# A change to a kernel

A Trainium2 kernel in raw Bass. Each change is traced through the code before it is run; then its result is given, and at the end why.

## The inputs

The reference program's inputs, by name, type and shape:

~~~text
x: float32 [16, 256, 256]
ctx_1024: float32 [16, 256, 256]
g_xattn: float32 [1]
g_ffn: float32 [1]
L0_xattn_W_kv: float32 [512, 256]
L0_xattn_b_kv: float32 [512]
L0_xattn_W_out: float32 [256, 256]
L0_xattn_b_out: float32 [256]
L0_ffn_gate_w: float32 [8, 256]
L0_ffn_w1: float32 [8, 256, 1024]
L0_ffn_w2: float32 [8, 1024, 256]
~~~

## The kernel

This version passes the check below. Parts that the changes do not touch are left out, as marked.

~~~python
from contextlib import ExitStack
import concourse.bass as bass
from concourse import mybir
def flamingo_gated_block_kernel(nc, x, ctx_in, g_xattn, g_ffn, W_kv, b_kv, W_out, b_out, gate_w, w1, w2, out):
    fp32 = mybir.dt.float32
    bf16 = mybir.dt.bfloat16
    f32r = mybir.dt.float32r
    ALU = mybir.AluOpType
    ACT = mybir.ActivationFunctionType
    AX = mybir.AxisListType
    B, T, D = x.shape
    E, _, F = w1.shape
    P = 128
    H = 16
    DK = D // H
    CAP = 2 * T // E
    G = 4
    BG = B // G
    J = T // P
    TG = BG * J
    DC = D // P
    FC = F // P
    EP = E // 2
    HK, HC = 10, 11
    HP = H - min(HK, HC)
    BV = 2
    NR = TG + 2
    EPS = 1e-5
# ... lines 29 to 32 left out
    x2_d = nc.dram_tensor("x2_scratch", [B * J, P, D], fp32).ap()
    Q = 4
    FQ = F // Q
    w1_q = w1.rearrange("e (c p) (q f) -> e q p c f", p=P, q=Q)
    w1x_d = nc.dram_tensor("w1_parts", [E * Q, P, 2, DC, FQ], fp32).ap()
    w2_d = w2.rearrange("e (f p) d -> e p f d", p=P)
    es = ExitStack()
    with es:
        def sb(name, shape, dt=fp32):
            return es.enter_context(nc.sbuf_tensor(name, shape, dt))
        def sb_overlaid(first, second):
            with nc.sbuf_tensor(*first) as one:
                pass
            return one, sb(*second)
        def sem(name):
            return es.enter_context(nc.semaphore(name))
        def sems(name, k):
            return [sem(f"{name}{i}") for i in range(k)]
        ident = sb("ident", [P, P])
        minus_ident = sb("minus_ident", [P, P], f32r)
# ... lines 53 to 59 left out
        woT = sb("woT", [P, DC, D])
        gwT = sb("gwT", [P, DC, E])
        bias_b = sb("bias_b", [3, 3 * D], bf16)
        xt = sb("xt", [P, 4, D])
        ct = sb("ct", [P, 2, D])
        ctT = sb("ctT", [P, DC, P])
        q = sb("q", [P, 2, D])
        kvs = sb("kvs", [P, 2, 2 * D])
        hp1, prod_v = sb_overlaid(("hp1", [P, max(HK, HC) * DK * DK], f32r), ("prod_v", [P, max(HK, HC) * DK * DK], fp32))
        prod_p = sb("prod_p", [P, HP * DK * DK])
        wrow = prod_v[:, 0:6 * D].rearrange("p (a c) -> p a c", c=D)
        bias_row = prod_v[0:1, 6 * D:9 * D]
        gwrow = prod_v[0:E, 9 * D:10 * D]
        bias_pc = prod_p[0:1, :].bitcast(bf16)[:, 0:9 * D].rearrange("o (k n) -> o k n", k=3)
        tree_a = sb("tree_a", [P, HP * DK * 8])
        tree_b = sb("tree_b", [P, HP * DK * 4])
        tree_c = sb("tree_c", [P, HP * DK * 2])
        S = sb("S", [P, H * DK])
        Sc = sb("Sc", [P, H * DK])
        mx = sb("mx", [P, H])
        Ex = sb("Ex", [P, H * DK])
        den = sb("den", [P, H])
        rden = sb("rden", [P, H])
        co = sb("co", [P, D])
        con = sb("con", [P, D])
        coT = sb("coT", [P, DC, P])
        x2 = sb("x2", [P, 2, D])
        st1 = sb("st1", [P, 6])
        st2 = sb("st2", [P, 6])
        mv = sb("mv", [P, 2, 2])
        ve = sb("ve", [P, 2])
        rs = sb("rs", [P, 2])
        xn = sb("xn", [P, 2, D])
        xnh = sb("xnh", [P, TG, D], f32r)
        xnl = sb("xnl", [P, TG, D], f32r)
        xnT = sb("xnT", [P, DC, P])
        lg = sb("lg", [P, J, BG, E])
        lgs = sb("lgs", [P, J, BG, E])
        gmx = sb("gmx", [P, J * BG])
        pe_ = sb("pe_", [P, J, BG, E])
        gsum = sb("gsum", [P, J * BG])
        grec = sb("grec", [P, J * BG])
        pr = sb("pr", [P, J, BG, E])
        work, mask, cum = (prod_v[0:BG * E, T * k:T * (k + 1)] for k in range(3))
        top8 = sb("top8", [BG * E, 8])
        spare = sb("spare", [P, 1])
        posm = sb("posm", [P, T])
        posT = sb("posT", [P, J, BG, E])
        Sel, hT = sb_overlaid(("Sel", [P, BG, J, E, CAP], f32r), ("hT", [P, 2, FC, BG * CAP], fp32))
        xin = sb("xin", [P, 2, DC, E, BG, CAP], f32r)
        GT = sb("GT", [P, BG, EP, T])
        w1in, w1s = sb_overlaid(("w1in", [P, Q, 2, DC, FQ], fp32), ("w1s", [P, Q, 2, DC, FQ], f32r))
        w2l, w2s = sb_overlaid(("w2l", [P, 2, FC, D], f32r), ("w2s", [P, 2, FC, D], fp32))
        w2h = xnh
        hh = [xnl[:, :, :], hp1[:, 0:FC * BG * CAP].rearrange("p (f n) -> p f n", f=FC)]
        hl = Sel[:, :, :, :, :].rearrange("p (x y) j e s -> p x (y j e s)", x=2).rearrange("p x (f n) -> p x f n", f=FC)
        ys = sb("ys", [P, 2, 2, D])
        Y = sb("Y", [P, BG, EP, D])
        Gs = Y[:, :, :, :].rearrange("p b e t -> p b (e t)").rearrange("p b (j e s) -> p b j e s", j=J, e=E)
        w1raw = Y
        xr = sb("xr", [P, 4, D])
        bank = [es.enter_context(nc.psum_tensor(f"bank{i}", [P, 512], fp32)) for i in range(8)]
        KV, S0, S1, HB, YB = bank[0:2], bank[2], bank[3], bank[4:6], bank[6:8]
        XB = HB + [S1]
        CB = HB + YB
        rest_loaded = sem("rest_loaded")
        setup_loaded, setup_b, gates_loaded, gates_tanh = sem("setup_loaded"), sem("setup_b"), sem("gates_loaded"), sem("gates_tanh")
        ident_ready, consts_ready = sem("ident_ready"), sem("consts_ready")
        setup_t, setup_ev = sem("setup_t"), sem("setup_ev")
        bias_rows, bias_step, bias_moved = sem("bias_rows"), sem("bias_step"), sem("bias_moved")
        mv_set, grec_ready = sem("mv_set"), sem("grec_ready")
        x_loaded, c_loaded = sems("x_loaded", 4), sems("c_loaded", 2)
        ctT_psum, ctT_ready, kv_psum, kvs_ready = sem("ctT_psum"), sem("ctT_ready"), sem("kv_psum"), sem("kvs_ready")
        st_x, st_x2, mv_ready, ve_ready, rs_ready = sem("st_x"), sem("st_x2"), sem("mv_ready"), sem("ve_ready"), sem("rs_ready")
        q_ready, xn_ready = sem("q_ready"), sem("xn_ready")
        xnh_ready, xnl_ready = sem("xnh_ready"), sem("xnl_ready")
        prodv_s, prodp_s, tree_s = sem("prodv_s"), sem("prodp_s"), sem("tree_s")
        Sv_done, Sp_done, mx_done, Sc_ready, E_ready, den_done, rden_done = (
            sem("Sv_done"), sem("Sp_done"), sem("mx_done"), sem("Sc_ready"), sem("E_ready"), sem("den_done"), sem("rden_done"))
        cov_done, cop_done, con_ready = sem("cov_done"), sem("cop_done"), sem("con_ready")
        coT_psum, coT_ready, wo_psum, x2_ready, x2_stored = (
            sem("coT_psum"), sem("coT_ready"), sem("wo_psum"), sem("x2_ready"), sems("x2_stored", 2))
        xnT_psum, xnT_ready, lg_psum, lg_ready = sem("xnT_psum"), sem("xnT_ready"), sem("lg_psum"), sem("lg_ready")
        gstep, gexp_ready, pr_ready, prT_psum, work_ready, found8, removed8, mask_ready, cum_ready, posm_ready = (
            sem("gstep"), sem("gexp_ready"), sem("pr_ready"), sem("prT_psum"), sem("work_ready"), sem("found8"),
            sem("removed8"), sem("mask_ready"), sem("cum_ready"), sem("posm_ready"))
        posT_psum, posT_ready, sel_ready = sem("posT_psum"), sem("posT_ready"), sem("sel_ready")
        w2h_ready, w2l_ready, hh_ready, hl_ready = sem("w2h_ready"), sem("w2l_ready"), sem("hh_ready"), sem("hl_ready")
        gs_ready, gsv_ready = sem("gs_ready"), sem("gsv_ready")
        gt_psum, gt_ready, xin_psum, xin_ready = sem("gt_psum"), sem("gt_ready"), sem("xin_psum"), sem("xin_ready")
        w1_loaded, w2_loaded = sems("w1_loaded", Q), sems("w2_loaded", 2)
        raw_loaded, high_made, low_psum, low_made, parts_stored = (
            sems("raw_loaded", Q), sem("high_made"), sem("low_psum"), sem("low_made"), sems("parts_stored", Q))
        minus_ready, w1_ready = sem("minus_ready"), sem("w1_ready")
        h_psum, h_ready, y_psum, y_ready = sem("h_psum"), sem("h_ready"), sem("y_psum"), sem("y_ready")
        y_moved = [sems("y_moved_even", 2), sems("y_moved_odd", 2)]
        comb_psum, fin_ready = sem("comb_psum"), sem("fin_ready")
        xr_loaded, out_stored = sems("xr_loaded", 4), sems("out_stored", 4)
        out_done = sem("out_done")
        block = es.enter_context(nc.Block())
        @block.sync
        def _(sp):
            def load_x(g, i):
                t = g * TG + i
                if not (isinstance(g, int) and g == 0 and i < 4):
                    sp.wait_ge(x2_ready, t - 3)
                sp.dma_start(xt[:, i % 4, :], x_t[bass.ds(t, 1)].rearrange("o p c -> p (o c)")).then_inc(x_loaded[i % 4], 16)
            def load_c(g, i):
                t = g * TG + i
                if not (isinstance(g, int) and g == 0 and i < 2):
                    sp.wait_ge(ctT_psum, t - 1)
                sp.dma_start(ct[:, i % 2, :], c_t[bass.ds(t, 1)].rearrange("o p c -> p (o c)")).then_inc(c_loaded[i % 2], 16)
            def store_x2(g, i, known=False):
                t = g * TG + i
                if not known:
                    sp.wait_ge(x2_ready, t + 1)
                sp.dma_start(x2_d[bass.ds(t, 1)].rearrange("o p c -> p (o c)"), x2[:, i % 2, :]).then_inc(x2_stored[i % 2], 16)
            def load_w1(g, e, k):
                if not (isinstance(g, int) and g == 0 and e == 0):
                    sp.wait_ge(h_psum, Q * (g * E + e - 1) + k + 1)
                sp.dma_start(w1in[:, k], w1x_d[Q * (e % E) + k]).then_inc(w1_loaded[k], 16)
            def load_raw(e, k):
                if e > 0:
                    sp.wait_ge(low_psum, Q * (e - 1) + k + 1)
                sp.dma_start(w1raw[:, k, 0:DC, :], w1_q[e, k]).then_inc(raw_loaded[k], 16)
            def store_parts(e, k):
                sp.wait_ge(low_made, Q * e + k + 1)
                sp.dma_start(w1x_d[Q * e + k], w1s[:, k].bitcast(fp32)).then_inc(parts_stored[k], 16)
            def load_w2(g, e):
                if not (isinstance(g, int) and g == 0 and e < 2):
                    sp.wait_ge(y_psum, 2 * (g * E + e - 1))
                sp.dma_start(w2s[:, e % 2, :, :], w2_d[e % E]).then_inc(w2_loaded[e % 2], 16)
            def move_y(g, e):
                n = g * E + e
                sp.wait_ge(y_ready, 2 * n + 2)
                for beta in range(2):
                    rows = slice(CAP * (e % 2), CAP * (e % 2) + CAP)
                    sp.dma_start(Y[rows, beta:BG:2, e // 2, :], ys[CAP * beta:CAP * beta + CAP, e % 2, :, :]).then_inc(y_moved[e % 2][beta], 16)
            def load_xr(g, i):
                if i >= 4:
                    sp.wait_ge(out_stored[i % 4], 16 * (g + 1))
                sp.dma_start(xr[:, i % 4, :], x2_d[bass.ds(g * TG + i, 1)].rearrange("o p c -> p (o c)")).then_inc(xr_loaded[i % 4], 16)
            def finish(g):
                for i in range(TG):
                    store_out(g, i)
                    if i + 4 < TG:
                        load_xr(g, i + 4)
                sp.wait_ge(out_done, 16 * (TG - 4) * (g + 1))
            def store_out(g, i):
                t = g * TG + i
                sp.wait_ge(fin_ready, t + 1)
                sp.dma_start(o_t[bass.ds(t, 1)].rearrange("o p c -> p (o c)"), xr[:, i % 4, :]).then_inc(out_stored[i] if i < 4 else out_done, 16)
            sp.dma_start(con[0:1, 0:D], b_kv.rearrange("(o a n) -> o a n", o=1, a=2)[:, 0, :]).then_inc(setup_b, 16)
            sp.dma_start(co[0:1, 0:D], b_kv.rearrange("(o a n) -> o a n", o=1, a=2)[:, 1, :]).then_inc(setup_b, 16)
            sp.dma_start(bias_row[0:1, 2 * D:3 * D], b_out.rearrange("(o n) -> o n", o=1)).then_inc(setup_b, 16)
            sp.dma_start(ct[:, 0, :], c_t[0]).then_inc(c_loaded[0], 16)
            for a in range(DC):
                sp.dma_start(wrow[:, 4 + a, :], W_out[P * a:P * (a + 1), :]).then_inc(rest_loaded, 16)
            sp.dma_start(gwrow[:, :], gate_w).then_inc(rest_loaded, 16)
            sp.dma_start(xt[:, 0, :], x_t[0]).then_inc(x_loaded[0], 16)
            sp.dma_start(gates[:, 0:1], g_xattn.rearrange("(a n) -> a n", a=1).broadcast_to([P, 1])).then_inc(gates_loaded, 16)
            sp.dma_start(gates[:, 1:2], g_ffn.rearrange("(a n) -> a n", a=1).broadcast_to([P, 1])).then_inc(gates_loaded, 16)
            load_x(0, 1)
            load_c(0, 1)
            sp.wait_ge(bias_step, 5)
            for k in range(3):
                sp.dma_start(bias_b[k:k + 1, :], bias_pc[0:1, k, :]).then_inc(bias_moved, 16)
            load_x(0, 2)
            for k in range(Q):
                load_raw(0, k)
            for e in range(2):
                load_w2(0, e)
            def slot_loads(g, i):
                if i + 3 < TG:
                    load_x(g, i + 3)
                if i + 2 < TG:
                    load_c(g, i + 2)
            for i in range(TG):
                slot_loads(0, i)
                for k in range(Q):
                    store_parts(i, k)
                    if i + 1 < E:
                        load_raw(i + 1, k)
                if i > 0:
                    store_x2(0, i - 1)
            for stored in parts_stored:
                sp.wait_ge(stored, 16 * E)
# ... lines 247 to 282 left out
        def _(pool):
# ... lines 284 to 297 left out
            def rsqrt(n):
                pool.wait_ge(ve_ready, n + 1)
                pool.tensor_tensor(rs[:, :], ve[:, :], neg_half[:, :], ALU.pow).then_inc(rs_ready, 1)
# ... lines 301 to 316 left out
            def low_xn(g, i):
                pool.wait_ge(xnh_ready, g * TG + i + 1)
                pool.tensor_tensor(xnl[:, i, :], xn[:, i % 2, :], xnh[:, i, :].bitcast(fp32), ALU.subtract).then_inc(xnl_ready, 1)
            def attention(g):
                for i in range(TG):
                    tile_of(g, i)
                    if i > 0:
                        low_xn(g, i - 1)
                rsqrt(NR * g + TG + 1)
                low_xn(g, TG - 1)
            def gated_selection(g):
                for b in range(BG - BV):
                    pool.wait_ge(sel_ready, g * BG + b + 1)
                    for j in range(J):
                        ins = pool.tensor_tensor(Gs[:, b, j], Sel[:, b, j].bitcast(fp32), pr[:, j, b, :].unsqueeze(2).broadcast_to([P, E, CAP]), ALU.mult)
                    ins.then_inc(gs_ready, 1)
            pool.iota(iota1[:, :], pattern=[[1, CAP]], base=1, channel_multiplier=0,
                      allow_small_or_imprecise_dtypes=True).then_inc(consts_ready, 1)
# ... lines 335 to 339 left out
            pool.wait_ge(ident_ready, 2)
            pool.tensor_scalar(minus_ident[:, :], ident[:, :], -1.0, None, ALU.mult).then_inc(minus_ready, 1)
            pool.wait_ge(consts_ready, 2)
            rsqrt(0)
# ... lines 344 to 350 left out
        def _(dve):
            def first(g, i=0):
                return isinstance(g, int) and g == 0 and i == 0
            def wait_apart(sem, value):
                dve.wait_ge(sem, value)
                dve.memset(spare[:, :], 0.0)
            def products(heads, in0, in1, dst, n, done):
                full = [P, heads, DK, DK]
                in0, in1 = in0.unsqueeze(1).broadcast_to(full), in1.unsqueeze(2).broadcast_to(full)
                pv = prod_v[:, 0:heads * DK * DK].rearrange("p (h a b) -> p h a b", a=DK, b=DK)
                dve.tensor_tensor(pv, in0, in1, ALU.mult).then_inc(prodv_s, 1)
                dve.wait_ge(prodv_s, n + 1)
                dve.tensor_reduce(dst, prod_v[:, 0:heads * DK * DK].rearrange("p (r b) -> p r b", b=DK), axis=AX.X, op=ALU.add).then_inc(done, 1)
# ... lines 364 to 379 left out
            def make_q(g, i):
                dve.tensor_scalar(q[:, i % 2, :], xt[:, i % 4, :], mv[:, 0, 0:1], rs[:, 0:1], ALU.subtract, ALU.mult).then_inc(q_ready, 1)
            def make_xn(g, i):
                if i == 0:
                    dve.wait_ge(xin_psum, 2 * DC * BG * g)
                dve.tensor_scalar(xn[:, i % 2, :], x2[:, i % 2, :], mv[:, 1, 0:1], rs[:, 1:2], ALU.subtract, ALU.mult).then_inc(xn_ready, 1)
            def residual(g, i):
                t = g * TG + i
                dve.wait_ge(wo_psum, t + 1)
                if not (isinstance(g, int) and g == 0 and i < 2):
                    dve.wait_ge(x2_stored[i % 2], 16 * (g * (TG // 2) + i // 2))
                dve.scalar_tensor_tensor(x2[:, i % 2, :], S0[:, 0:D], tanh_g[:, 0:1], xt[:, i % 4, :],
                                         ALU.mult, ALU.add).then_inc(x2_ready, 1)
# ... lines 393 to 433 left out
            def first_q(g):
                dve.wait_ge(rs_ready, NR * g + 1)
                make_q(g, 0)
            def end_attention(g):
                residual(g, TG - 1)
                stats(g, None, TG - 1)
                dve.wait_ge(rs_ready, NR * g + NR)
                make_xn(g, TG - 1)
# ... lines 442 to 475 left out
            def last_sum(g, i):
                dve.wait_ge(comb_psum, g * TG + i + 1)
                dve.wait_ge(xr_loaded[i % 4], 16 * (g * (TG // 4) + i // 4) + 16)
                dve.scalar_tensor_tensor(xr[:, i % 4, :], CB[i % 4][:, 0:D], tanh_g[:, 1:2], xr[:, i % 4, :],
                                         ALU.mult, ALU.add).then_inc(fin_ready, 1)
            def selection(g, gl):
# ... lines 482 to 485 left out
                for b in range(BG):
# ... lines 487 to 489 left out
                    for j in range(J):
                        ins = dve.tensor_tensor(Sel[:, b, j], iota1[:, :].unsqueeze(1).broadcast_to([P, E, CAP]),
                                                posT[:, j, b, :].unsqueeze(2).broadcast_to([P, E, CAP]), ALU.is_equal)
                    ins.then_inc(sel_ready, 1)
                if gl is not None:
                    last_sum(gl, 6)
                    last_sum(gl, 7)
            def gated_selection(g):
                dve.wait_ge(sel_ready, BG * (g + 1))
                for b in range(BG - BV, BG):
                    for j in range(J):
                        ins = dve.tensor_tensor(Gs[:, b, j], Sel[:, b, j].bitcast(fp32), pr[:, j, b, :].unsqueeze(2).broadcast_to([P, E, CAP]), ALU.mult)
                    ins.then_inc(gsv_ready, 1)
            def take_GT(g):
                for b in range(BG):
                    for j in range(J):
                        dve.wait_ge(gt_psum, J * (g * BG + b) + j + 1)
                        dve.tensor_copy(GT[:, b, :, P * j:P * (j + 1)], YB[j][:, :].rearrange("p (e t) -> p e t", e=EP)).then_inc(gt_ready, 1)
# ... lines 508 to 524 left out
                            dve.wait_ge(hh_ready, Q * e + k + 1)
                            dve.tensor_tensor(hl[:, e % 2, fs, :], hT[:, e % 2, fs, :], hh[e % 2][:, fs, :].bitcast(fp32), ALU.subtract).then_inc(hl_ready, 1)
            dve.memset(ones_f[:, :], 1.0).then_inc(consts_ready, 1)
            dve.memset(ones_b[:, :], 1.0).then_inc(consts_ready, 1)
            dve.memset(posm[:, :], 0.0).then_inc(consts_ready, 1)
            dve.wait_ge(setup_b, 3 * 16)
            for half, row in enumerate((con, co)):
                src = row[0:1, 0:D].rearrange("o (t d two) -> o two t d", d=DK, two=2)
                hk = H // 2
                dve.tensor_copy(bias_row[0:1, D // 2 * half:D // 2 * (half + 1)].rearrange("o (t d) -> o t d", d=DK), src[:, 0])
                dve.tensor_copy(bias_row[0:1, D:2 * D].rearrange("o (d t) -> o t d", t=H)[:, hk * half:hk * (half + 1), :], src[:, 1]).then_inc(bias_rows, 1)
            dve.wait_ge(bias_rows, 2)
            for k in range(3):
                dve.tensor_copy(bias_pc[0:1, k, :], bias_row[0:1, :]).then_inc(bias_step, 1)
                dve.wait_ge(bias_step, 2 * k + 1)
                if k < 2:
                    dve.tensor_tensor(bias_row[0:1, :], bias_row[0:1, :], bias_pc[0:1, k, :], ALU.subtract).then_inc(bias_step, 1)
                    dve.wait_ge(bias_step, 2 * k + 2)
            dve.memset(mv[:, 1, :], 1.0).then_inc(mv_set, 1)
            dve.wait_ge(mv_set, 1)
            stats(0, 0, None)
            first_q(0)
            dve.wait_ge(gates_tanh, 1)
            for i in range(TG):
                tile_of(0, i)
            end_attention(0)
            gate_softmax(0)
            choose_tokens(0, None)
            selection(0, None)
            with dve.Fori(0, G - 1) as g:
                stats(g + 1, 0, None)
                gated_selection(g)
                first_q(g + 1)
                for i in range(TG):
                    tile_of(g + 1, i)
                end_attention(g + 1)
                gate_softmax(g + 1)
                choose_tokens(g + 1, g)
                selection(g + 1, g)
            gated_selection(G - 1)
            take_GT(G - 1)
            split_experts(G - 1)
            for i in range(TG):
                last_sum(G - 1, i)
        @block.scalar
        def _(act):
            def copy(dst, src, done):
                act.activation(dst, src, ACT.Copy).then_inc(done, 1)
            def take_ctT(g, i):
                act.wait_ge(ctT_psum, g * TG + i + 1)
                copy(ctT[:, :, :].rearrange("p c t -> p (c t)"), S0[:, 0:D], ctT_ready)
            def take_kv(g, i):
                t = g * TG + i
                act.wait_ge(kv_psum, t + 1)
                if not (isinstance(g, int) and g == 0 and i < 2):
                    act.wait_ge(cop_done, t - 1)
                copy(kvs[:, i % 2, :], KV[i % 2][:, :], kvs_ready)
            def exponentials(g, i):
                t = g * TG + i
                act.wait_ge(Sc_ready, t + 1)
                if not (isinstance(g, int) and g == 0 and i == 0):
                    act.wait_ge(cov_done, t)
                    act.wait_ge(cop_done, t)
                act.activation(Ex[:, :], Sc[:, :], ACT.Exp, scale=DK ** -0.5).then_inc(E_ready, 1)
            def take_coT(g, i):
                act.wait_ge(coT_psum, g * TG + i + 1)
                copy(coT[:, :, :].rearrange("p c t -> p (c t)"), S1[:, 0:D], coT_ready)
            def round_xn(g, i):
                act.wait_ge(xn_ready, g * TG + i + 1)
                copy(xnh[:, i, :], xn[:, i % 2, :], xnh_ready)
            def take_xnT(g, i):
                act.wait_ge(xnT_psum, g * TG + i + 1)
                copy(xnT[:, :, :].rearrange("p c t -> p (c t)"), S1[:, 0:D], xnT_ready)
            def take_logits(g, i):
                act.wait_ge(lg_psum, g * TG + i + 1)
                copy(lg[:, i % J, i // J, :], S1[:, D:D + E], lg_ready)
            def gelu(g, e, k):
                act.wait_ge(h_psum, Q * (g * E + e) + k + 1)
                if e < 2 and k == 0:
                    act.wait_ge(gs_ready, (BG - BV) * (g + 1))
                    act.wait_ge(gsv_ready, BV * (g + 1))
                act.activation(hT[:, e % 2, 2 * k:2 * k + 2, :].rearrange("p f n -> p (f n)"), HB[k % 2][:, :], ACT.Gelu).then_inc(h_ready, 1)
            def take_y(g, e, pair):
                n = g * E + e
                act.wait_ge(y_psum, 2 * n + pair + 1)
                if e >= 2:
                    for beta in range(2):
                        act.wait_ge(y_moved[e % 2][beta], 16 * (g * (E // 2) + e // 2))
                copy(ys[:, e % 2, pair, :], YB[pair][:, 0:D], y_ready)
            def take_xin(g, b):
                for m in range(2 * DC):
                    act.wait_ge(xin_psum, 2 * DC * (g * BG + b) + m + 1)
                    copy(xin[:, m // DC, m % DC, :, b, :], XB[(2 * DC * b + m) % 3][:, :].rearrange("p (e s) -> p e s", e=E), xin_ready)
            def type_w1(g, e, k):
                n = g * E + e
                act.wait_ge(w1_loaded[k], 16 * (n + 1))
                copy(w1s[:, k], w1in[:, k], w1_ready)
            def make_high(e, k):
                act.wait_ge(raw_loaded[k], 16 * (e + 1))
                if e > 0:
                    act.wait_ge(parts_stored[k], 16 * e)
                copy(w1s[:, k, 0], w1raw[:, k, 0:DC, :], high_made)
            def take_low(e, k):
                act.wait_ge(low_psum, Q * e + k + 1)
                copy(w1s[:, k, 1], CB[k][:, :].rearrange("p (c f) -> p c f", c=DC), low_made)
            def split_w1(e, ks):
                for k in ks:
                    make_high(e, k)
                for k in ks:
                    take_low(e, k)
            def take_GT(g, b):
                for j in range(J):
                    act.wait_ge(gt_psum, J * (g * BG + b) + j + 1)
                    copy(GT[:, b, :, P * j:P * (j + 1)], YB[j][:, :].rearrange("p (e t) -> p e t", e=EP), gt_ready)
            def begin_experts(g):
                for b in range(BG):
                    take_xin(g, b)
                    if b > 0 and not isinstance(g, int):
                        take_GT(g, b - 1)
            def gate_exp(g):
                act.wait_ge(gstep, 3 * g + 2)
                act.activation(pe_[:, :, :, :].rearrange("p j b e -> p (j b e)"),
                               lgs[:, :, :, :].rearrange("p j b e -> p (j b e)"), ACT.Exp).then_inc(gexp_ready, 1)
            def slots(ga, gf):
                for s in range(TG):
                    if ga is not None and s + 1 < TG:
                        take_ctT(ga, s + 1)
                    if gf is not None and s == 0:
                        type_w1(gf, 0, 2)
                        type_w1(gf, 0, 3)
                        if ga is not None:
                            exponentials(ga, 0)
                    if gf is not None:
                        gelu(gf, s, 0)
                        gelu(gf, s, 1)
                        if s == 0 and ga is not None:
                            take_GT(gf, BG - 1)
                        if s > 0:
                            type_w1(gf, s, 2)
                    if ga is not None and s > 0:
                        take_coT(ga, s - 1)
                    if ga is not None and s + 1 < TG:
                        take_kv(ga, s + 1)
                    if gf is not None and s > 0:
                        type_w1(gf, s, 3)
                    if gf is None:
                        split_w1(s, (0, 1))
                    if ga is not None and (gf is None or s > 0):
                        exponentials(ga, s)
                    if gf is None:
                        split_w1(s, (2, 3))
                    if ga is not None and s > 0:
                        round_xn(ga, s - 1)
                    if gf is not None and s > 0:
                        take_y(gf, s - 1, 0)
                    if gf is not None:
                        gelu(gf, s, 2)
                        gelu(gf, s, 3)
                        if ga is not None or s + 1 < E:
                            type_w1(gf, s + 1, 0)
                    if ga is not None and s > 0:
                        take_xnT(ga, s - 1)
                    if gf is not None and s > 0:
                        take_y(gf, s - 1, 1)
                    if ga is not None and s > 0:
                        take_logits(ga, s - 1)
                    if gf is not None and (ga is not None or s + 1 < E):
                        type_w1(gf, s + 1, 1)
                if ga is not None:
                    take_coT(ga, TG - 1)
                if gf is not None:
                    take_y(gf, E - 1, 0)
                if ga is not None:
                    round_xn(ga, TG - 1)
                    take_xnT(ga, TG - 1)
                    take_logits(ga, TG - 1)
                    gate_exp(ga)
                if gf is not None:
                    take_y(gf, E - 1, 1)
            def first_loads(g):
                for i in range(2):
                    act.dma_start(ct[:, i, :], c_t[bass.ds(g * TG + i, 1)].rearrange("o p c -> p (o c)")).then_inc(c_loaded[i], 16)
                for i in range(3):
                    act.dma_start(xt[:, i, :], x_t[bass.ds(g * TG + i, 1)].rearrange("o p c -> p (o c)")).then_inc(x_loaded[i], 16)
            for a in range(DC):
                rows = W_kv[2 * P * a:2 * P * (a + 1), :].rearrange("(n two) c -> two n c", two=2)
                for kv in range(2):
                    act.dma_start(wrow[:, 2 * kv + a, :], rows[kv]).then_inc(setup_loaded, 16)
            take_ctT(0, 0)
            for c in range(DC):
                act.wait_ge(setup_t, c + 1)
                src = bank[4 + 2 * c]
                act.activation(wkvT[:, c, 0:D], src[:, 0:D], ACT.Copy)
                act.activation(wkvT[:, c, D:2 * D].rearrange("p (d t) -> p t d", t=H),
                               src[:, D:2 * D].rearrange("p (t d) -> p t d", d=DK), ACT.Copy).then_inc(setup_ev, 1)
            for c in range(DC):
                act.wait_ge(setup_t, DC + c + 1)
                src = bank[5 + 2 * c]
                act.activation(woT[:, c, :], src[:, 0:D], ACT.Copy)
                act.activation(gwT[:, c, :], src[:, D:D + E], ACT.Copy).then_inc(setup_ev, 1)
            act.wait_ge(gates_loaded, 2 * 16)
            act.activation(tanh_g[:, :], gates[:, :], ACT.Tanh).then_inc(gates_tanh, 1)
            take_kv(0, 0)
            slots(0, None)
            for k in range(2):
                type_w1(0, 0, k)
            with act.Fori(0, G - 1) as g:
                first_loads(g + 1)
                take_ctT(g + 1, 0)
                take_kv(g + 1, 0)
                begin_experts(g)
                slots(g + 1, g)
            begin_experts(G - 1)
            slots(None, G - 1)
        @block.tensor
        def _(pe):
            def transposes(dst, src, n):
                for c in range(n):
                    ins = pe.transpose(dst[:, P * c:P * (c + 1)], src[:, P * c:P * (c + 1)], ident[:, :])
                return ins
            def ctx_transposes(g, i):
                t = g * TG + i
                pe.wait_ge(c_loaded[i % 2], 16 * (g * (TG // 2) + i // 2) + 16)
                if i == 0 and not isinstance(g, int):
                    pe.wait_ge(posT_ready, g)
                transposes(S0, ct[:, i % 2, :], DC).then_inc(ctT_psum, 1)
            def project_kv(g, i):
                t = g * TG + i
                pe.wait_ge(ctT_ready, t + 1)
                if not (isinstance(g, int) and g == 0 and i < 2):
                    pe.wait_ge(cov_done, t - 1)
                for c in range(DC):
                    pe.matmul(KV[i % 2][:, :], ctT[:, c, :], wkvT[:, c, :], start=(c == 0), stop=False)
                if isinstance(g, int) and i == 0:
                    pe.wait_ge(bias_moved, 3 * 16)
                pe.matmul(KV[i % 2][:, :], ones_b[:, :], bias_b[:, 0:2 * D], start=False, stop=True).then_inc(kv_psum, 1)
            def co_transposes(g, i):
                t = g * TG + i
                pe.wait_ge(con_ready, t + 1)
                if i == 0 and not isinstance(g, int):
                    pe.wait_ge(work_ready, g)
                if i > 0:
                    pe.wait_ge(lg_ready, t)
                transposes(S1, con[:, :], DC).then_inc(coT_psum, 1)
            def project_out(g, i):
                pe.wait_ge(coT_ready, g * TG + i + 1)
                for c in range(DC):
                    pe.matmul(S0[:, 0:D], coT[:, c, :], woT[:, c, :], start=(c == 0), stop=False)
                pe.matmul(S0[:, 0:D], ones_b[:, :], bias_b[:, 2 * D:3 * D], start=False, stop=True).then_inc(wo_psum, 1)
            def xn_transposes(g, i):
                pe.wait_ge(xn_ready, g * TG + i + 1)
                transposes(S1, xn[:, i % 2, :], DC).then_inc(xnT_psum, 1)
            def logits(g, i):
                pe.wait_ge(xnT_ready, g * TG + i + 1)
                for c in range(DC):
                    ins = pe.matmul(S1[:, D:D + E], xnT[:, c, :], gwT[:, c, :], start=(c == 0), stop=(c == DC - 1))
                ins.then_inc(lg_psum, 1)
            def hidden(g, e, k):
                n = g * E + e
                pe.wait_ge(w1_ready, Q * n + k + 1)
                if e == 0 and k < 2:
                    pe.wait_ge(xin_ready, 2 * DC * BG * (g + 1))
                else:
                    pe.wait_ge(h_ready, 4 * n + k - 1)
                terms = [(c, w, x_) for c in range(DC) for w, x_ in ((0, 0), (0, 1), (1, 0))]
                for f in range(2):
                    for m, (c, w, x_) in enumerate(terms):
                        ins = pe.matmul(HB[k % 2][:, D * f:D * (f + 1)], w1s[:, k, w, c, P * f:P * (f + 1)],
                                        xin[:, x_, c, e, :, :].rearrange("p b s -> p (b s)"), start=(m == 0), stop=(m == len(terms) - 1))
                ins.then_inc(h_psum, 1)
            def outputs(g, e, pair):
                n = g * E + e
                last = isinstance(g, int)
                if pair == 0 and not last:
                    pe.wait_ge(w2_loaded[e % 2], 16 * (g * (E // 2) + e // 2) + 16)
                    pe.wait_ge(h_ready, 4 * n + 4)
                if pair == 0 and last:
                    pe.wait_ge(hl_ready, Q * (e + 1))
                if e == 0:
                    pe.wait_ge(gt_ready, J * BG * (g + 1))
                else:
                    pe.wait_ge(y_ready, 2 * (n - 1) + pair + 1)
                cols = slice(P * pair, P * (pair + 1))
                for f in range(FC):
                    if not last:
                        ins = pe.matmul(YB[pair][:, 0:D], hT[:, e % 2, f, cols], w2s[:, e % 2, f, :],
                                        start=(f == 0), stop=(f == FC - 1))
                        continue
                    if pair == 0 and f % (FC // 2) == 0:
                        pe.wait_ge(w2l_ready, 2 * e + f // (FC // 2) + 1)
                    pe.matmul(YB[pair][:, 0:D], hh[e % 2][:, f, cols], w2h[:, f, :], start=(f == 0), stop=False)
                    pe.matmul(YB[pair][:, 0:D], hh[e % 2][:, f, cols], w2l[:, e % 2, f, :], start=False, stop=False)
                    ins = pe.matmul(YB[pair][:, 0:D], hl[:, e % 2, f, cols], w2h[:, f, :], start=False, stop=(f == FC - 1))
                ins.then_inc(y_psum, 1)
            def gather(g, b):
                n = g * BG + b
                if b == 0:
                    pe.wait_ge(xnl_ready, TG * (g + 1))
                pe.wait_ge(sel_ready, g * BG + max(b, 2) + 1)
                for m in range(2 * DC):
                    if b > 0 or m >= 3:
                        pe.wait_ge(xin_ready, 2 * DC * n + m - 2)
                    part, c = (xnh, xnl)[m // DC], m % DC
                    for j in range(J):
                        ins = pe.matmul(XB[(2 * DC * b + m) % 3][:, :], part[:, J * b + j, P * c:P * (c + 1)],
                                        Sel[:, b, j, :, :].rearrange("p e s -> p (e s)"), start=(j == 0), stop=(j == J - 1))
                    ins.then_inc(xin_psum, 1)
            def gate_transposes(g, b):
                n = g * BG + b
                if b == 0:
                    pe.wait_ge(gsv_ready, BV * g + 1)
                if b < BG - BV:
                    pe.wait_ge(gs_ready, (BG - BV) * g + b + 1)
                else:
                    pe.wait_ge(gsv_ready, BV * g + b - (BG - BV) + 1)
                for j in range(J):
                    if b > 0:
                        pe.wait_ge(gt_ready, J * (n - 1) + j + 1)
                    transposes(YB[j], Gs[:, b, j, :, :].rearrange("p e s -> p (e s)"), EP).then_inc(gt_psum, 1)
            def begin_experts(g):
                for b in range(BG):
                    gather(g, b)
                    if b > 0:
                        gate_transposes(g, b - 1)
            def combine(g, i, pairs=range(EP)):
                b, j = i // J, i % J
                if i == 0:
                    for moved in y_moved[0] + y_moved[1]:
                        pe.wait_ge(moved, 16 * ((E // 2) * g + pairs[-1] + 1))
                if i == 2:
                    pe.wait_ge(y_ready, 2 * E * (g + 1))
                if i >= 4:
                    pe.wait_ge(fin_ready, TG * g + i - 3)
                for ep in pairs:
                    ins = pe.matmul(CB[i % 4][:, 0:D], GT[:, b, ep, P * j:P * (j + 1)], Y[:, b, ep, :],
                                    start=(ep == 0), stop=(ep == EP - 1))
                if ep == EP - 1:
                    ins.then_inc(comb_psum, 1)
            def low_part(e, k):
                pe.wait_ge(high_made, Q * e + k + 1)
                if e > 0:
                    pe.wait_ge(low_made, Q * (e - 1) + k + 1)
                pe.matmul(CB[k][:, :], ident[:, :], w1raw[:, k, 0:DC, :].rearrange("p c f -> p (c f)"), start=True, stop=False)
                pe.matmul(CB[k][:, :], minus_ident[:, :], w1s[:, k, 0].rearrange("p c f -> p (c f)"),
                          start=False, stop=True).then_inc(low_psum, 1)
            def begin_combine(g):
                for i in range(2):
                    combine(g, i, range(0, EP - 1))
                for i in range(2):
                    combine(g, i, range(EP - 1, EP))
            def slots(ga, gf):
                for s in range(TG):
                    if ga is not None and s + 1 < TG:
                        ctx_transposes(ga, s + 1)
                    if gf is not None:
                        hidden(gf, s, 0)
                        hidden(gf, s, 1)
                        if s == 0:
                            gate_transposes(gf, BG - 1)
                    if ga is not None and s > 0:
                        co_transposes(ga, s - 1)
                    if ga is not None and s + 1 < TG:
                        project_kv(ga, s + 1)
                    if ga is not None and s > 0:
                        project_out(ga, s - 1)
                    if gf is None:
                        for k in range(Q):
                            low_part(s, k)
                    if gf is not None and s > 0:
                        outputs(gf, s - 1, 0)
                    if gf is not None:
                        hidden(gf, s, 2)
                        hidden(gf, s, 3)
                    if ga is not None and s > 0:
                        xn_transposes(ga, s - 1)
                    if gf is not None and s > 0:
                        outputs(gf, s - 1, 1)
                    if ga is not None and s > 0:
                        logits(ga, s - 1)
            def end_attention(g, gf):
# ... lines 905 to 913 left out
                for j in range(J):
                    ins = pe.transpose(S1[0:BG * E, P * j:P * (j + 1)], pr[:, j, :, :].rearrange("p b e -> p (b e)"), ident[:, :])
                ins.then_inc(prT_psum, 1)
                if gf is not None:
                    begin_combine(gf)
# ... lines 919 to 924 left out
            def position_transposes(g):
                pe.wait_ge(posm_ready, g + 1)
                for j in range(J):
                    ins = pe.transpose(S0[:, P * j:P * (j + 1)], posm[:, P * j:P * (j + 1)], ident[:, :])
                ins.then_inc(posT_psum, 1)
            pe.wait_ge(ident_ready, 2)
            ctx_transposes(0, 0)
            pe.wait_ge(setup_loaded, 4 * 16)
            for c in range(DC):
                for a in range(4):
                    ins = pe.transpose(bank[4 + 2 * c][:, P * a:P * (a + 1)], wrow[:, a, P * c:P * (c + 1)], ident[:, :])
                ins.then_inc(setup_t, 1)
            pe.wait_ge(rest_loaded, 3 * 16)
            for c in range(DC):
# ... lines 939 to 944 left out
            pe.wait_ge(setup_ev, 2 * DC)
            pe.wait_ge(minus_ready, 1)
            slots(0, None)
            end_attention(0, None)
# ... lines 949 to 961 left out
_INS = ['x', 'ctx_1024', 'g_xattn', 'g_ffn', 'L0_xattn_W_kv', 'L0_xattn_b_kv', 'L0_xattn_W_out', 'L0_xattn_b_out',
        'L0_ffn_gate_w', 'L0_ffn_w1', 'L0_ffn_w2']
_OUTS = [((16, 256, 256), 'float32')]
def kernel(**inputs):
# ... lines 966 to 971 left out
    for name in _INS:
        a = _np.ascontiguousarray(inputs[name])
        arrays[f"in_{name}_dram"] = a
        args.append(nc.dram_tensor(f"in_{name}_dram", a.shape, _mybir.dt.from_np(a.dtype), kind="ExternalInput").ap())
    for i, (shape, dtype) in enumerate(_OUTS):
        dt = _mybir.dt.from_np(_np.dtype(dtype))
        args.append(nc.dram_tensor(f"out_{i}_dram", shape, dt, kind="ExternalOutput").ap())
# ... lines 979 to 983 left out
~~~

## The check

Each version is built for the chip and then run in the instruction-level simulator with its race detector on. The run must end, and the outputs must be finite and agree with the reference within bounds. A version can fail by a data race, a semaphore race, a deadlock, NaN or inf, wrong values, a read of memory that it has not written, or a refusal by the build. The simulator fills memory that was never written with NaN and refuses most reads of bytes that still belong to an earlier tile.

## Change 1, to the kernel above

~~~diff
--- before.py
+++ after.py
@@ -150,7 +150,7 @@
         w1_loaded, w2_loaded = sems("w1_loaded", Q), sems("w2_loaded", 2)
         raw_loaded, high_made, low_psum, low_made, parts_stored = (
             sems("raw_loaded", Q), sem("high_made"), sem("low_psum"), sem("low_made"), sems("parts_stored", Q))
-        minus_ready, w1_ready = sem("minus_ready"), sem("w1_ready")
+        minus_ready = sem("minus_ready")
         h_psum, h_ready, y_psum, y_ready = sem("h_psum"), sem("h_ready"), sem("y_psum"), sem("y_ready")
         y_moved = [sems("y_moved_even", 2), sems("y_moved_odd", 2)]
         comb_psum, fin_ready = sem("comb_psum"), sem("fin_ready")
@@ -615,10 +615,6 @@
                 for m in range(2 * DC):
                     act.wait_ge(xin_psum, 2 * DC * (g * BG + b) + m + 1)
                     copy(xin[:, m // DC, m % DC, :, b, :], XB[(2 * DC * b + m) % 3][:, :].rearrange("p (e s) -> p e s", e=E), xin_ready)
-            def type_w1(g, e, k):
-                n = g * E + e
-                act.wait_ge(w1_loaded[k], 16 * (n + 1))
-                copy(w1s[:, k], w1in[:, k], w1_ready)
             def make_high(e, k):
                 act.wait_ge(raw_loaded[k], 16 * (e + 1))
                 if e > 0:
@@ -650,8 +646,6 @@
                     if ga is not None and s + 1 < TG:
                         take_ctT(ga, s + 1)
                     if gf is not None and s == 0:
-                        type_w1(gf, 0, 2)
-                        type_w1(gf, 0, 3)
                         if ga is not None:
                             exponentials(ga, 0)
                     if gf is not None:
@@ -659,14 +653,10 @@
                         gelu(gf, s, 1)
                         if s == 0 and ga is not None:
                             take_GT(gf, BG - 1)
-                        if s > 0:
-                            type_w1(gf, s, 2)
                     if ga is not None and s > 0:
                         take_coT(ga, s - 1)
                     if ga is not None and s + 1 < TG:
                         take_kv(ga, s + 1)
-                    if gf is not None and s > 0:
-                        type_w1(gf, s, 3)
                     if gf is None:
                         split_w1(s, (0, 1))
                     if ga is not None and (gf is None or s > 0):
@@ -680,16 +670,12 @@
                     if gf is not None:
                         gelu(gf, s, 2)
                         gelu(gf, s, 3)
-                        if ga is not None or s + 1 < E:
-                            type_w1(gf, s + 1, 0)
                     if ga is not None and s > 0:
                         take_xnT(ga, s - 1)
                     if gf is not None and s > 0:
                         take_y(gf, s - 1, 1)
                     if ga is not None and s > 0:
                         take_logits(ga, s - 1)
-                    if gf is not None and (ga is not None or s + 1 < E):
-                        type_w1(gf, s + 1, 1)
                 if ga is not None:
                     take_coT(ga, TG - 1)
                 if gf is not None:
@@ -726,8 +712,6 @@
             act.activation(tanh_g[:, :], gates[:, :], ACT.Tanh).then_inc(gates_tanh, 1)
             take_kv(0, 0)
             slots(0, None)
-            for k in range(2):
-                type_w1(0, 0, k)
             with act.Fori(0, G - 1) as g:
                 first_loads(g + 1)
                 take_ctT(g + 1, 0)
@@ -781,7 +765,7 @@
                 ins.then_inc(lg_psum, 1)
             def hidden(g, e, k):
                 n = g * E + e
-                pe.wait_ge(w1_ready, Q * n + k + 1)
+                pe.wait_ge(w1_loaded[k], 16 * (n + 1))
                 if e == 0 and k < 2:
                     pe.wait_ge(xin_ready, 2 * DC * BG * (g + 1))
                 else:
@@ -789,7 +773,7 @@
                 terms = [(c, w, x_) for c in range(DC) for w, x_ in ((0, 0), (0, 1), (1, 0))]
                 for f in range(2):
                     for m, (c, w, x_) in enumerate(terms):
-                        ins = pe.matmul(HB[k % 2][:, D * f:D * (f + 1)], w1s[:, k, w, c, P * f:P * (f + 1)],
+                        ins = pe.matmul(HB[k % 2][:, D * f:D * (f + 1)], w1in[:, k, w, c, P * f:P * (f + 1)].bitcast(f32r),
                                         xin[:, x_, c, e, :, :].rearrange("p b s -> p (b s)"), start=(m == 0), stop=(m == len(terms) - 1))
                 ins.then_inc(h_psum, 1)
             def outputs(g, e, pair):
~~~

### Trace

1. The hunks in order.
   - The semaphore `w1_ready` is dropped.
   - ACT's `type_w1` is removed. It waited on `w1_loaded[k]`, copied `w1in[:, k]` (fp32) to `w1s[:, k]` (f32r) and incremented `w1_ready`.
   - Its calls are removed: two in slot 0, two per later slot for parts 2 and 3, two for the next expert's parts 0 and 1, and two before the loop.
   - `hidden` on PE now waits `w1_loaded[k] >= 16 * (n + 1)` instead of `w1_ready >= Q * n + k + 1`.
   - The stationary operand changes from `w1s[...]` to `w1in[...].bitcast(f32r)`.

2. Names. `w1_ready` had one incrementer (`type_w1`) and one waiter (`hidden`); both are gone. No printed line still uses it. `w1_loaded` is created as `sems("w1_loaded", Q)` before the block, so PE can use it. `f32r` is in scope.

3. Bytes under the operand. `sb_overlaid(("w1in", ... fp32), ("w1s", ... f32r))` opens `w1in`, closes it, then allocates `w1s` with the same shape and four-byte elements, so the two lie on the same bytes. The removed copy therefore ran in place: it moved nothing and changed only the dtype under which an engine last wrote the bytes. `w1in[:, k, w, c, P*f:P*(f+1)]` has the same offsets as before: k in 0..3, w in 0..1, c in 0..1, f in 0..1, 128 columns each.

4. Are the values the same? `make_high` writes `w1s[:, k, 0]` as f32r and `take_low` writes `w1s[:, k, 1]` as f32r. `store_parts` sends `w1s[:, k].bitcast(fp32)` to `w1x_d`, fp32 to fp32. `load_w1` brings `w1x_d[Q * (e % E) + k]` back to `w1in[:, k]`, again fp32 to fp32. The stored bits are already rounded f32r values, and a second rounding of them should leave them as they are. Numerically the two versions coincide, so wrong values do not follow from the diff.

5. Does PE wait for the right load? Each part k has its own semaphore, one load per expert.
   - n=0, k=0: PE waits 16, the first load's full increment.
   - n=1, k=2: PE waits 32. That load waits `h_psum >= Q*0 + 2 + 1 = 3`, after part 2 of expert 0 was consumed.
   - n=31, k=3: PE waits 512. Its load waits `h_psum >= 4*30 + 4 = 124`.
   
   A next load on the same semaphore cannot be issued until the matmuls of its predecessor have finished, so two increments never overlap. The Trainium skill's DMA page says only the full 16 means the data has landed, and each wait takes the full count. The SP lines that call `load_w1` lie in the omitted part; the old `type_w1` needed the same loads in the same order.

6. Can the load overwrite bytes still being read? Formerly ACT's copy sat between load and matmul; now the chain is load, PE, `h_psum`, next load. `ins.then_inc(h_psum, 1)` sits on the last matmul of the part, and the tensor page says matmuls complete in program order. The first loads follow `sp.wait_ge(stored, 16 * E)` for every part, hence after `low_made` and `low_psum`. No reader or writer of `w1s` remains open.

7. Did `w1_ready` also protect a PSUM bank? `hidden(n, 0)` overwrites HB[0], read by `gelu(n-1, 2)`. For e > 0 it waits `h_ready >= 4n - 1`, which counts that gelu. k=1 waits 4n (gelu 3), k=2 waits 4n+1 (gelu 0 of n), k=3 waits 4n+2. For e = 0 and k < 2 the wait `xin_ready >= 2*DC*BG*(g+1)` covers the `take_xin` reads of HB through XB. For e=0, k=2 the wait is `4n+1`, still printed. All bank reuse is closed without `w1_ready`.

8. Deadlock? ACT now waits for less, and PE waits directly on what ACT waited for. In slot 0 ACT goes to `exponentials(ga, 0)` and then `gelu(gf, 0, 0)`, whose `h_psum` needs PE's `hidden`, which needs `w1_loaded[0]` and `xin_ready`. ACT has already issued every `take_xin`. No cycle appears.

9. Is the operand acceptable as f32r? The dtype is now only asserted by a view. A survey of the printed f32r matmul operands follows.
   - `minus_ident`: declared f32r, written by Pool's `tensor_scalar`.
   - `w1s[:, k, 0]` in `low_part`: written as f32r by ACT.
   - `xnh`, `xnl`, `Sel`: declared f32r and written as f32r by ACT, Pool and DVE.
   - `xin`: written as f32r by ACT.
   - `hl`, a view of `Sel`: written as f32r by DVE. `hh` and `w2h` lie in f32r tensors, and `w2l` is declared f32r too; the lines that write these are omitted.
   
   Every printed bitcast goes the other way, from f32r to fp32, for arithmetic or a DMA. No printed fp32 bytes are fed to PE as f32r by a bitcast.

10. Who last writes the bytes now? Before the change it was ACT, with an f32r output. After it, it is SP's `dma_start` into `w1in`, an fp32 destination. The DMA page says a float32r source is read as float32, so a float32r destination always casts, and a cast belongs to the GpSimd path; this DMA therefore produces plain fp32. The earlier in-place copy, named `type_w1`, cost ACT time for every part of every expert and altered no value. Its only effect beyond ordering was to make an f32r-typed engine write the producer. That points to a build rule that an f32r matmul operand must come from an instruction that rounds to f32r. The Trainium skill does not state that rule, so the step rests on the kernel's structure.

11. Weighing. Ordering, counts, banks, bytes and values all close. The open place is `w1in[...].bitcast(f32r)`, whose producer is a fp32 DMA, where all the printed producers round. A refusal would come at the build, ahead of any simulated step. The forecast is a refusal by the build; if no such check exists, the version should pass, since `w1_loaded[k] >= 16 * (n + 1)` and `h_psum` close the new read on both sides.

Verdict before the run: the build refuses it (chance of passing: 17 in 100).

### Result

The version passed the check. It also gave the right result on a Trainium2 chip.

## Why change 1 passed

A near version read memory that it had not written, or went out of bounds:

~~~text
RuntimeError: Attempt to read data for sbuf tensor w1s (id: 64) accessed memory that's potentially conflicting with
  - w1in (line 44, 
~~~

From that version to this one:

~~~diff
--- before.py
+++ after.py
@@ -774,5 +774,5 @@
                 for f in range(2):
                     for m, (c, w, x_) in enumerate(terms):
-                        ins = pe.matmul(HB[k % 2][:, D * f:D * (f + 1)], w1s[:, k, w, c, P * f:P * (f + 1)],
+                        ins = pe.matmul(HB[k % 2][:, D * f:D * (f + 1)], w1in[:, k, w, c, P * f:P * (f + 1)].bitcast(f32r),
                                         xin[:, x_, c, e, :, :].rearrange("p b s -> p (b s)"), start=(m == 0), stop=(m == len(terms) - 1))
                 ins.then_inc(h_psum, 1)
~~~

The easiest place to break is the operand of `hidden`. `w1in` and `w1s` are laid by `sb_overlaid` on the same bytes. With `type_w1` gone, the last writer before the matmul is the load into `w1in[:, k]`; nothing rewrites those bytes as `w1s` after the setup split.

The near version differs only in still reading `w1s[:, k, w, c, P * f:P * (f + 1)]`. Its message names a read of `w1s` that conflicts with `w1in`. The removed copy had, besides its dtype, renewed the bytes under the name `w1s`. Here `w1in[...].bitcast(f32r)` reads the name the DMA wrote, so that check is met. The deciding rule, that most reads, this matmul's among them, must use the tensor that last wrote the bytes, comes from the stated check and the message. In the kernel before the change, `type_w1` protected the `w1s` read.

Values hold: `make_high` and `take_low` write f32r parts, and `store_parts` and the load move them as fp32 bits. Order holds: `pe.wait_ge(w1_loaded[k], 16 * (n + 1))` waits for the full increment, and the next load of part k waits `h_psum` at `Q * (g * E + e - 1) + k + 1`. The build accepted the bitcast, and the separate chip run gave the right result.

The trace in hindsight. Step 10 went wrong. From the name `type_w1` and a survey of producers it inferred "a build rule that an f32r matmul operand must come from an instruction that rounds to f32r". The rule as worded does not hold for `w1in`, which a DMA loads from `w1x_d`, and the version passed.

Step 3 opened the way: it says the copy "changed only the dtype". The copy also changed the tensor name that owned the bytes. `copy(w1s[:, k], w1in[:, k], w1_ready)`, the overlay and the stated refusal of bytes belonging to an earlier tile gave a complete reason for it. Asking who last wrote the bytes under the name now read would have shown that the new operand meets the read check. Step 10 asked who writes last but weighed only dtype.

Step 9 is also false in saying every printed bitcast goes from f32r to fp32: `prod_p[0:1, :].bitcast(bf16)` goes from fp32 to bf16. Steps 5 to 8 recount correctly.

To carry over. When a copy between two overlaid tensors is removed, check that each later read uses the name under which the bytes were last written, and that its wait moves to that writer's semaphore. Do not forecast a build refusal from a pattern in the kernel alone.
